# A change to a kernel

A Trainium2 kernel in raw Bass for eight cores. Each change is traced through the code before it is run; then its result is given, and at the end why.

## The inputs

From the reference program:

~~~python
kernel_name = 'mk_seq_preln_d1_jaxref_1024_888129'
def setup_inputs(seed: int = 0):
    np.random.seed(seed)
    _w = jnp.asarray
    def _L0_attn_setup():
        import jax, jax.numpy as jnp
        import numpy as np
        B, N, DIM = (2, 4096, 1024)
        H, DH, F = (16, 64, 256)
        key = jax.random.key(seed)
        ks = jax.random.split(key, 12)
        s = 1.0 / np.sqrt(DIM)
        inp = {'x': jax.random.normal(ks[0], (B, N, DIM), jnp.float32), 'Wq': jax.random.normal(ks[1], (DIM, H * DH), jnp.float32) * s, 'bq': jax.random.normal(ks[2], (H * DH,), jnp.float32) * 0.02, 'Wk': jax.random.normal(ks[3], (DIM, H * DH), jnp.float32) * s, 'bk': jax.random.normal(ks[4], (H * DH,), jnp.float32) * 0.02, 'Wv': jax.random.normal(ks[5], (DIM, H * DH), jnp.float32) * s, 'bv': jax.random.normal(ks[6], (H * DH,), jnp.float32) * 0.02, 'Wproj': jax.random.normal(ks[7], (H * DH, DIM), jnp.float32) * s, 'bproj': jax.random.normal(ks[8], (DIM,), jnp.float32) * 0.02, 'wq_feat': jax.random.normal(ks[9], (DH, F), jnp.float32) / np.sqrt(DH), 'wk_feat': jax.random.normal(ks[10], (DH, F), jnp.float32) / np.sqrt(DH)}
        return inp
    _L0_attn_in = _L0_attn_setup()
    def _L0_ffn_setup():
        import jax, jax.numpy as jnp
        import numpy as np
        D_MODEL = 1024
        D_FF = 4096
        NUM_EXPERTS = 8
        B, N = (16, 1024)
        key = jax.random.key(seed)
        ks = jax.random.split(key, 7)
        s_in = 1.0 / np.sqrt(D_MODEL)
        s_ff = 1.0 / np.sqrt(D_FF)
        return {'x': jax.random.normal(ks[0], (B, N, D_MODEL), dtype=jnp.float32), 'Wr': jax.random.uniform(ks[1], (D_MODEL, NUM_EXPERTS), jnp.float32, -s_in, s_in), 'br': jax.random.uniform(ks[2], (NUM_EXPERTS,), jnp.float32, -s_in, s_in), 'W1': jax.random.uniform(ks[3], (NUM_EXPERTS, D_MODEL, D_FF), jnp.float32, -s_in, s_in), 'b1': jax.random.uniform(ks[4], (NUM_EXPERTS, D_FF), jnp.float32, -s_in, s_in), 'W2': jax.random.uniform(ks[5], (NUM_EXPERTS, D_FF, D_MODEL), jnp.float32, -s_ff, s_ff), 'b2': jax.random.uniform(ks[6], (NUM_EXPERTS, D_MODEL), jnp.float32, -s_ff, s_ff)}
    _L0_ffn_in = _L0_ffn_setup()
    _d = {
        "L0_attn_x": _L0_attn_in["x"],
        "L0_attn_Wq": _L0_attn_in["Wq"],
        "L0_attn_bq": _L0_attn_in["bq"],
        "L0_attn_Wk": _L0_attn_in["Wk"],
        "L0_attn_bk": _L0_attn_in["bk"],
        "L0_attn_Wv": _L0_attn_in["Wv"],
        "L0_attn_bv": _L0_attn_in["bv"],
        "L0_attn_Wproj": _L0_attn_in["Wproj"],
        "L0_attn_bproj": _L0_attn_in["bproj"],
        "L0_attn_wq_feat": _L0_attn_in["wq_feat"],
        "L0_attn_wk_feat": _L0_attn_in["wk_feat"],
        "L0_ffn_Wr": _L0_ffn_in["Wr"],
        "L0_ffn_br": _L0_ffn_in["br"],
        "L0_ffn_W1": _L0_ffn_in["W1"],
        "L0_ffn_b1": _L0_ffn_in["b1"],
        "L0_ffn_W2": _L0_ffn_in["W2"],
        "L0_ffn_b2": _L0_ffn_in["b2"],
    }
    _x0 = _d["L0_attn_x"]
    _d["L0_attn_x"] = jax.random.normal(jax.random.fold_in(jax.random.key(seed), 1), (8, 8192, 1024), dtype=_x0.dtype)
    del _x0
    return _d
~~~

## The kernel

This version passes the check below.

~~~python
import contextlib
import numpy as np
import ml_dtypes
import concourse.bass as bass
import concourse.mybir as mybir
from concourse.bass_utils import run_bass_kernel_spmd
F32 = mybir.dt.float32
BF16 = mybir.dt.bfloat16
I32 = mybir.dt.int32
AF = mybir.ActivationFunctionType
ALU = mybir.AluOpType
AXX = mybir.AxisListType.X
N_CORES = 8
SEQ = 8192
D = 1024
H = 16
FD = 256
DFF = 4096
NEXP = 8
TG = 512
NG = SEQ // TG
NSUB = SEQ // 128
NU = 8 * NG
TC = 256
NCT = SEQ // TC
LAG_Q = 7
LAG_N = 2
LAG_P = 12
RING = 4
NSLOT = NU + LAG_P + 8
Y_ACT = range(52, 63)
KB = 1024
SMALL0 = 16512
MAIN0 = 20352
MAIN_END = MAIN0 + 204 * KB
W1_BLOCKS = [(0, 1), (1, 2), (2, 3), (3, 4), (4, 6), (6, 8),
             (8, 12), (12, 16), (16, 24), (24, 32)]
W2_BLOCKS = [(0, 8), (8, 18), (18, 25), (25, 32)]
TILES = [(0, 1), (2,)] + [(h, h + 1) for h in range(3, NCT - 1, 2)] + [(NCT - 1,)]
F1_ORDER = [(t, fc) for f0, f1e in W1_BLOCKS for t in range(2) for fc in range(f0, f1e)]
F1_ORDER += [(t, fc) for t in range(2, len(TILES)) for fc in range(32)]
F1_POS = {tf: i for i, tf in enumerate(F1_ORDER)}
F1_DONE = [max(F1_POS[(t, fc)] for fc in range(32)) + 1 for t in range(len(TILES))]
TILE_OF = {h: t for t, hs in enumerate(TILES) for h in hs}
def build_program():
    nc = bass.Bass("TRN2", target_bir_lowering=False)
    x_d = nc.dram_tensor("x", [SEQ, D], F32, kind="ExternalInput")
    wq_d = nc.dram_tensor("wq", [2, 128, 8, 512], F32, kind="ExternalInput")
    wk_d = nc.dram_tensor("wk", [2, 128, 8, 512], F32, kind="ExternalInput")
    wv_d = nc.dram_tensor("wv", [2, 128, 8, 512], F32, kind="ExternalInput")
    wp_d = nc.dram_tensor("wp", [2, 128, 8, 512], F32, kind="ExternalInput")
    bc_d = nc.dram_tensor("bcols", [128, 16], F32, kind="ExternalInput")
    bvr_d = nc.dram_tensor("bvrep", [128, D], F32, kind="ExternalInput")
    bpr_d = nc.dram_tensor("bprep", [128, D], F32, kind="ExternalInput")
    wqf_d = nc.dram_tensor("wqf", [128, FD], F32, kind="ExternalInput")
    wkf_d = nc.dram_tensor("wkf", [128, FD], F32, kind="ExternalInput")
    wr_d = nc.dram_tensor("wr", [128, 512], F32, kind="ExternalInput")
    rc_d = nc.dram_tensor("rconst", [128, 24], F32, kind="ExternalInput")
    w1_d = nc.dram_tensor("w1", [NEXP * 32, 128, D], F32, kind="ExternalInput")
    b1_d = nc.dram_tensor("b1", [NEXP * 32, 128], F32, kind="ExternalInput")
    w2_d = nc.dram_tensor("w2", [NEXP * DFF, D], F32, kind="ExternalInput")
    b2_d = nc.dram_tensor("b2", [NEXP * 32, 32], F32, kind="ExternalInput")
    eye_d = nc.dram_tensor("eyebf", [128, 128], BF16, kind="ExternalInput")
    out_d = nc.dram_tensor("out", [SEQ, D], F32, kind="ExternalOutput")
    x1_scr = nc.dram_tensor("x1scr", [SEQ, D], F32, kind="Internal")
    xn_scr = nc.dram_tensor("xnscr", [NG, 128, 8, TG], BF16, kind="Internal")
    y_scr = nc.dram_tensor("yscr", [SEQ, D], BF16, kind="Internal")
    ctx = contextlib.ExitStack()
    def at(name, shape, dt, off):
        return nc.alloc_sbuf_tensor_at(name, shape, dt, offset=off)
    small_at = [SMALL0]
    def small(name, shape, dt):
        n = 4 * int(np.prod(shape[1:]))
        t = at(name, shape, dt, small_at[0])
        small_at[0] += (n + 31) // 32 * 32
        assert small_at[0] <= MAIN0
        return t
    def main(name, shape, dt, kb):
        return at(name, shape, dt, MAIN0 + int(kb * KB))
    def sem(name):
        return ctx.enter_context(nc.semaphore(name))
    epscol = small("epscol", [128, 1], F32)
    seq128 = small("seq128", [128, 128], F32)
    part = small("part", [128, 1], F32)
    self32 = small("self32", [128, 136], F32)
    selb = small("selb", [128, 136], BF16)
    dsm = small("dsm", [128, 8], F32)
    rec = small("rec", [128, 8], F32)
    rc = small("rconst_s", [128, 24], F32)
    cand = small("cand", [128, 8], F32)
    smax = small("smax", [128, 1], F32)
    eseli = small("eseli", [128, 1], I32)
    b1selT = small("b1selT", [128, 32], F32)
    bcols = small("bcols_s", [128, 16], F32)
    bkc, bqc = bcols[:, 0:8], bcols[:, 8:16]
    warm = small("warm", [128, 1], F32)
    bst = small("bst", [128, 48], F32)
    mv = [small(f"mv{i}", [128, 8], F32) for i in range(2)]
    lnv = [small(f"lnv{i}", [128, 4], F32) for i in range(2)]
    rstd = [small(f"rstd{i}", [128, 4], F32) for i in range(2)]
    bsty = small("bsty", [128, 48], F32)
    mvy = small("mvy", [128, 8], F32)
    lnvy = small("lnvy", [128, 4], F32)
    rstdy = small("rstdy", [128, 4], F32)
    nmy = small("nmy", [128, 4], F32)
    nmry = small("nmry", [128, 4], F32)
    wk = main("wk_s", [128, 2, 8, 512], BF16, 0)
    wv = main("wv_s", [128, 2, 8, 512], BF16, 16)
    wq = main("wq_s", [128, 2, 8, 512], BF16, 32)
    wp = main("wp_s", [128, 2, 8, 512], BF16, 48)
    xnT = [main(f"xnT{i}", [128, 8, TG], BF16, 64 + 8 * i) for i in range(2)]
    kT = main("kT", [128, 8, TG], BF16, 80)
    v = [main(f"v{i}", [128, 4, H, 65], BF16, 88 + 8.125 * i) for i in range(2)]
    kp = [main(f"kp{i}", [128, 2, 1024], BF16, 104.25 + 4 * i) for i in range(2)]
    ctxacc = main("ctxacc", [128, 32, 65], F32, 112.25)
    xa = [main(f"xa{i}", [128, D], F32, 128.25 + 4 * i) for i in range(8)]
    xn = [main(f"xn{i}", [128, 4, D], BF16, 160.25 + 8 * i) for i in range(2)]
    bvrep = main("bvrep_s", [128, D], F32, 176.25)
    attk = [main(f"attk{i}", [128, 4, D], BF16, 8 * i) for i in range(2)]
    yacc = main("yacc", [128, D], F32, 122)
    attT = [main(f"attT{i}", [128, 8, TG], BF16, 16 + 8 * i) for i in range(2)]
    qT = main("qT", [128, 8, TG], BF16, 80)
    xb = [main(f"xb{i}", [128, D], F32, 88 + 4 * i) for i in range(8)]
    wr = main("wr_s", [128, 512], F32, 120)
    qp = [main(f"qp{i}", [128, 2048], BF16, 128.25 + 4 * i) for i in range(RING)]
    y = [main(f"y{i}", [128, D], BF16, 172.25 + 2 * i) for i in range(8)]
    b0 = 188.25
    eye = main("eye", [128, 128], BF16, b0)
    wqf = main("wqf_s", [128, FD], BF16, b0 + 0.25)
    wkf = main("wkf_s", [128, FD], BF16, b0 + 0.75)
    ctxT = main("ctxT", [128, 32, 65], BF16, b0 + 1.25)
    bprep = main("bprep_s", [128, D], F32, b0 + 7.25)
    dsb = main("dsb", [128, TG], F32, b0 + 11.25)
    w1 = main("w1_s", [128, 32, 8, 128], BF16, 0)
    yta = main("yta", [128, 8, 2 * TC], BF16, 64)
    ytb = main("ytb", [128, 8, TC], BF16, 72)
    x1c = [main(f"x1c{i}", [128, D], F32, 76 + 4 * i) for i in range(3)]
    b2rep = main("b2rep", [128, D], F32, 88)
    w2a = main("w2a", [128, 18, D], BF16, 92)
    w2b = main("w2b", [128, 14, D], BF16, 176)
    w2 = [w2a[:, i, :] for i in range(18)] + [w2b[:, i, :] for i in range(14)]
    hb = [main(f"hb{i}", [128, 32, TC], BF16, 128 + 16 * i) for i in range(3)]
    PF = [ctx.enter_context(nc.psum_tensor(f"pf{i}", [128, 1024], F32)) for i in range(2)]
    PK = ctx.enter_context(nc.psum_tensor("pk", [128, 512], F32))
    PV = ctx.enter_context(nc.psum_tensor("pv", [128, 512], F32))
    PN = ctx.enter_context(nc.psum_tensor("pn", [128, 1024], F32))
    PC, PT = PN[:, 0:512], PN[:, 512:1024]
    W_ALT = NU - LAG_P - LAG_Q + 1
    PTb = [b.bitcast(BF16) for b in (PT, PC, PF[1][:, 0:512], PF[1][:, 512:1024])]
    PNv = PN[:, :].rearrange("p (b c) -> p b c", c=512)[:, :, 0:260
                                                        ].rearrange("p b (k d) -> p b k d", d=65)
    PKV = [PK[:, :], PV[:, :]]
    P1 = [PF[0][:, 0:512], PF[0][:, 512:1024], PF[1][:, 0:512], PF[1][:, 512:1024]]
    P2 = [PK[:, :], PV[:, :], PC, PT]
    s_eye = sem("s_eye")
    s_bc = sem("s_bcols")
    s_bv = sem("s_bv")
    s_const = sem("s_const")
    s_wkf = sem("s_wkf")
    s_wqf = sem("s_wqf")
    s_wk = [sem(f"s_wk{i}") for i in range(2)]
    s_wv = [sem(f"s_wv{i}") for i in range(2)]
    s_wq = sem("s_wq")
    s_wp = sem("s_wp")
    s_ms = sem("s_memset")
    s_d = sem("s_dve_chain")
    s_xa = [sem(f"s_xa{i}") for i in range(8)]
    s_va = sem("s_va")
    s_ln = sem("s_ln")
    s_rstd = sem("s_rstd")
    s_aff = sem("s_aff")
    s_tp = sem("s_tp")
    s_tev = sem("s_tev")
    s_xtr = [sem(f"s_xtr{i}") for i in range(2)]
    s_xst = [sem(f"s_xst{i}") for i in range(2)]
    s_kmm = sem("s_kmm")
    s_kev = sem("s_kev")
    s_vmm = sem("s_vmm")
    s_vev = sem("s_vev")
    s_kf = sem("s_kf")
    s_kexp = sem("s_kexp")
    s_ctx = sem("s_ctx")
    s_cev = sem("s_cev")
    s_xnl = [sem(f"s_xnl{i}") for i in range(2)]
    s_qmm = sem("s_qmm")
    s_qev = sem("s_qev")
    s_qf = sem("s_qf")
    s_qexp = sem("s_qexp")
    s_n = sem("s_n")
    s_att = sem("s_att")
    s_atr = [sem(f"s_atr{i}") for i in range(4)]
    s_pr = sem("s_pr")
    s_xb = [sem(f"s_xb{i}") for i in range(8)]
    s_xbp = sem("s_xbp")
    s_x1 = sem("s_x1")
    s_x1st = [sem(f"s_x1st{i}") for i in range(8)]
    s_vy = sem("s_vy")
    s_rstdy = sem("s_rstdy")
    s_yd = sem("s_y_dve")
    s_ya = sem("s_y_act")
    s_nmr = sem("s_nmr")
    s_yacc = sem("s_yacc")
    s_ysm = sem("s_ysm")
    s_wr = sem("s_wr")
    s_yst = [sem(f"s_yst{i}") for i in range(8)]
    s_rdve = sem("s_router_dve")
    s_rpe = sem("s_router_pe")
    s_gb1 = sem("s_gb1")
    s_gb2 = sem("s_gb2")
    s_gw1 = [sem(f"s_gw1_{i}") for i in range(len(W1_BLOCKS))]
    s_gw2 = [sem(f"s_gw2_{i}") for i in range(4)]
    s_yta = sem("s_yta")
    s_ytb = sem("s_ytb")
    s_x1c = [sem(f"s_x1c{i}") for i in range(3)]
    s_f1 = sem("s_f1")
    s_hev = sem("s_hev")
    s_f2 = sem("s_f2")
    s_oc = sem("s_oc")
    s_ost = [sem(f"s_ost{i}") for i in range(3)]
    N_CONST = 2
    def p_bank(w):
        return PK[:, :] if w >= W_ALT and w % 2 == 1 else PV[:, :]
    def wait_y(eng, n):
        if n in Y_ACT:
            eng.wait_ge(s_ya, n - Y_ACT[0] + 1)
        elif n < Y_ACT[0]:
            eng.wait_ge(s_yd, n + 1)
        else:
            eng.wait_ge(s_yd, n + 1 - len(Y_ACT))
    def sp_prog(sp):
        def load_xa(n):
            if n >= 8:
                sp.wait_ge(s_aff, n - 7)
            sp.dma_start(out=xa[n % 8][:, :], in_=x_d[n * 128:(n + 1) * 128, :]
                         ).then_inc(s_xa[n % 8], 16)
        def load_xn(g):
            sp.wait_ge(s_xst[g % 2], 16 * (NG // 2))
            if g < 2:
                sp.wait_ge(s_vmm, 8 * (NG - 1 + g))
            else:
                sp.wait_ge(s_qmm, 8 * (g - 1))
            sp.dma_start(out=xnT[g % 2][:, :, :], in_=xn_scr[g]).then_inc(s_xnl[g % 2], 16)
        sp.dma_start(out=eye[:, :], in_=eye_d[:, :]).then_inc(s_eye, 16)
        for n in range(4):
            load_xa(n)
        sp.dma_start(out=bcols[:, :], in_=bc_d[:, :]).then_inc(s_bc, 16)
        sp.wait_ge(s_wk[0], 16)
        sp.dma_start(out=bvrep[:, :], in_=bvr_d[:, :]).then_inc(s_bv, 16)
        for n in range(4, 8):
            load_xa(n)
        sp.wait_ge(s_wv[1], 16)
        for n in range(8, 16):
            load_xa(n)
        sp.dma_start(out=bprep[:, :], in_=bpr_d[:, :]).then_inc(s_const, 16)
        sp.dma_start(out=rc[:, :], in_=rc_d[:, :]).then_inc(s_const, 16)
        for g in range(NG):
            if 4 <= g + 2 < NG:
                for s in range(4):
                    load_xa(4 * (g + 2) + s)
            if g < 2:
                sp.wait_ge(s_tev, 8 * (g + 1))
            else:
                for s in range(4):
                    sp.wait_ge(s_aff, 4 * g + s + 1)
                    if s == 0:
                        sp.wait_ge(s_kmm, 8 * (g - 1))
                        sp.wait_ge(s_vmm, 8 * (g - 1))
                        sp.wait_ge(s_xst[g % 2], 16 * (g // 2))
                    sp.dma_start_transpose(out=xnT[g % 2][:, :, s * 128:(s + 1) * 128],
                                           in_=xn[g % 2][:, s, :]).then_inc(s_xtr[g % 2], 16)
                sp.wait_ge(s_xtr[g % 2], 64 * (g // 2))
            sp.dma_start(out=xn_scr[g], in_=xnT[g % 2][:, :, :]).then_inc(s_xst[g % 2], 16)
        load_xn(0)
        load_xn(1)
        for u in range(NSLOT + 1):
            if u % 8 == 1 and 2 <= (u + 15) // 8 < NG:
                load_xn((u + 15) // 8)
            if u % 2 == 1 and 0 <= (u - LAG_P + 8) // 2 < NSUB:
                n = (u - LAG_P + 8) // 2
                if n < 8:
                    sp.wait_ge(s_cev, NU)
                    sp.wait_ge(s_qf, 2 * (u - 2))
                else:
                    wait_y(sp, n - 8)
                    sp.wait_ge(s_x1st[n % 8], 16 * (n // 8))
                sp.dma_start(out=xb[n % 8][:, :], in_=x_d[n * 128:(n + 1) * 128, :]
                             ).then_inc(s_xb[n % 8], 16)
            if u >= 10 and (u - 10) % 8 < 4 and (u - 10) // 8 < NG:
                g, s = (u - 10) // 8, (u - 10) % 8
                sp.wait_ge(s_att, 8 * (g + 1))
                if g >= 2:
                    sp.wait_ge(s_pr, 8 * (g - 1))
                sp.dma_start_transpose(out=attT[g % 2][:, :, s * 128:(s + 1) * 128],
                                       in_=attk[g % 2][:, s, :]).then_inc(s_atr[s], 16)
            if u % 2 == 0 and 0 <= (u - LAG_P - 2) // 2 < NSUB:
                n = (u - LAG_P - 2) // 2
                sp.wait_ge(s_x1, 2 * n + 2)
                sp.dma_start(out=x1_scr[n * 128:(n + 1) * 128, :], in_=xb[n % 8][:, :]
                             ).then_inc(s_x1st[n % 8], 16)
            w = u - LAG_P - 6
            if w >= 0 and w % 4 < 2 and w // 4 < NSUB // 2:
                n = 2 * (w // 4) + w % 4
                wait_y(sp, n)
                sp.dma_start(out=y_scr[n * 128:(n + 1) * 128, :], in_=y[n % 8][:, :]
                             ).then_inc(s_yst[n % 8], 16)
            if u == 3:
                sp.wait_ge(s_cev, NU)
                sp.dma_start(out=wr[:, :], in_=wr_d[:, :]).then_inc(s_wr, 16)
            if u in (NU - 9, NU - 8, NU - 1):
                t = (NU - 9, NU - 8, NU - 1).index(u)
                sp.wait_ge(s_qmm, NU if t == 2 else NU - 8)
                load_yt(sp, t, t)
        sp.wait_ge(s_gw1[5], 16)
        for n in range(3):
            load_x1(sp, n)
        for h in range(NCT):
            if h == 0:
                sp.wait_ge(s_f1, F1_DONE[1])
                load_yt(sp, 3, 0)
                load_yt(sp, 4, 1)
                load_yt(sp, NCT - 1, 2)
            elif h == 3 or (h % 2 == 0 and 4 <= h < NCT - 4):
                a = h + 3 - h % 2
                sp.wait_ge(s_f1, F1_DONE[TILE_OF[a] - 1])
                load_yt(sp, a, 0)
                load_yt(sp, a + 1, 1)
            for n in (2 * h, 2 * h + 1):
                sp.wait_ge(s_oc, 2 * n + 2)
                sp.dma_start(out=out_d[n * 128:(n + 1) * 128, :], in_=x1c[n % 3][:, :]
                             ).then_inc(s_ost[n % 3], 16)
                if n + 3 < NSUB:
                    sp.wait_ge(s_ost[n % 3], 16 * (n // 3 + 1))
                    load_x1(sp, n + 3)
        for i in range(3):
            sp.wait_ge(s_ost[i], 16 * len(range(i, NSUB, 3)))
    def load_yt(sp, h, i):
        for n in (2 * h, 2 * h + 1):
            sp.wait_ge(s_yst[n % 8], 16 * (n // 8 + 1))
        if i == 2:
            sp.dma_start_transpose(out=ytb[:, :, :], in_=y_scr[h * TC:(h + 1) * TC, :]
                                   ).then_inc(s_ytb, 16)
        else:
            sp.dma_start_transpose(out=yta[:, :, i * TC:(i + 1) * TC],
                                   in_=y_scr[h * TC:(h + 1) * TC, :]).then_inc(s_yta, 16)
    def load_x1(sp, n):
        sp.wait_ge(s_x1st[n % 8], 16 * (n // 8 + 1))
        sp.dma_start(out=x1c[n % 3][:, :], in_=x1_scr[n * 128:(n + 1) * 128, :]
                     ).then_inc(s_x1c[n % 3], 16)
    def act_prog(act):
        n_ln = [0]
        def rstd_of(s_var, n_var, var, ln, out, s_out):
            act.wait_ge(s_var, n_var)
            act.activation(ln, var, AF.Ln, bias=epscol[:, :], scale=1.0).then_inc(s_ln, 1)
            n_ln[0] += 1
            act.wait_ge(s_ln, n_ln[0])
            act.activation(out, ln, AF.Exp, bias=0.0, scale=-0.5).then_inc(s_out, 1)
        def rstd_0(s):
            rstd_of(s_va, s + 1, mv[0][:, 2 * s + 1:2 * s + 2], lnv[0][:, s:s + 1],
                    rstd[0][:, s:s + 1],
                    s_rstd)
        def rstd_a(g):
            rstd_of(s_va, 4 * (g + 1), mv[g % 2][:, 1:8:2], lnv[g % 2][:, 0:4],
                    rstd[g % 2][:, 0:4], s_rstd)
        def rstd_y(j):
            s = 2 * (j % 2)
            rstd_of(s_vy, 2 * (j + 1), mvy[:, 2 * s + 1:2 * s + 4:2], lnvy[:, s:s + 2],
                    rstdy[:, s:s + 2], s_rstdy)
        def rstd_y1(n):
            s = n % 4
            rstd_of(s_vy, n + 1, mvy[:, 2 * s + 1:2 * s + 2], lnvy[:, s:s + 1],
                    rstdy[:, s:s + 1], s_rstdy)
        def apply_y(n):
            s = n % 4
            c = 2 * (n - Y_ACT[0])
            act.activation(nmy[:, s:s + 1], mvy[:, 2 * s:2 * s + 1], AF.Copy, bias=0.0,
                           scale=-1.0).then_inc(s_nmr, 1)
            act.wait_ge(s_rstdy, n // 2 + 1 + n // (NSUB - 1))
            act.wait_ge(s_nmr, c + 1)
            act.activation(nmry[:, s:s + 1], nmy[:, s:s + 1], AF.Identity, bias=0.0,
                           scale=rstdy[:, s:s + 1]).then_inc(s_nmr, 1)
            act.wait_ge(s_nmr, c + 2)
            act.wait_ge(s_yacc, n - 7)
            act.wait_ge(s_yst[n % 8], 16 * (n // 8))
            act.activation(y[n % 8][:, :], xb[n % 8][:, :], AF.Identity,
                           bias=nmry[:, s:s + 1], scale=rstdy[:, s:s + 1]).then_inc(s_ya, 1)
        def t_ev(g, p):
            n, s, half = 8 * g + p, p // 2, p % 2
            act.wait_ge(s_tp, n + 1)
            act.activation(xnT[g][:, 4 * half:4 * half + 4, s * 128:(s + 1) * 128],
                           PTb[n % 4][:, 0:512].rearrange("p (c t) -> p c t", t=128),
                           AF.Copy).then_inc(s_tev, 1)
        def k_ev(g, p):
            act.wait_ge(s_kmm, 8 * g + p + 1)
            act.activation(kT[:, p, :], PKV[p % 2] if g == 0 else PK[:, :], AF.Identity, bias=bkc[:, p:p + 1], scale=1.0
                           ).then_inc(s_kev, 1)
        def k_exp(g, p):
            n = 8 * g + p
            for par in range(2):
                act.wait_ge(s_kf, 2 * n + par + 1)
                if par == 0 and n >= 2:
                    act.wait_ge(s_ctx, n - 1)
                act.activation(kp[p % 2][:, par, :], PF[par][:, :], AF.Exp).then_inc(s_kexp, 1)
        def q_ev(n):
            act.wait_ge(s_qmm, n + 1)
            act.activation(qT[:, n % 8, :], PK[:, :], AF.Identity,
                           bias=bqc[:, n % 8:n % 8 + 1], scale=1.0).then_inc(s_qev, 1)
        def q_exp(u, fc):
            act.wait_ge(s_qf, 2 * u + fc + 1)
            if fc == 0 and u >= RING:
                act.wait_ge(s_n, u - RING + 1)
            act.activation(qp[u % RING][:, fc * 1024:(fc + 1) * 1024], PF[fc][:, :], AF.Exp
                           ).then_inc(s_qexp, 1)
        act.wait_ge(s_ms, 1)
        act.activation(warm[:, :], epscol[:, :], AF.Ln, bias=epscol[:, :], scale=1.0)
        rstd_0(0)
        for s in range(1, 4):
            rstd_0(s)
            t_ev(0, 2 * s - 2)
            t_ev(0, 2 * s - 1)
        t_ev(0, 6)
        t_ev(0, 7)
        act.wait_ge(s_bc, 16)
        for p in range(8):
            k_ev(0, p)
        for s in range(4):
            rstd_of(s_va, 5 + s, mv[1][:, 2 * s + 1:2 * s + 2], lnv[1][:, s:s + 1],
                    rstd[1][:, s:s + 1], s_rstd)
        for p in range(8):
            t_ev(1, p)
        for g in range(NG):
            for p in range(8):
                if g == 0 and p == 1:
                    rstd_a(2)
                k_exp(g, p)
                if g + 1 < NG:
                    k_ev(g + 1, p)
                elif p >= 1:
                    if p == 1:
                        act.wait_ge(s_const, 16 * N_CONST)
                    q_ev(p - 1)
                if p == 4 and g + 3 < NG:
                    rstd_a(g + 3)
        for u in range(NSLOT + 1):
            if u + LAG_Q < NU:
                q_ev(u + LAG_Q)
            if u < NU:
                q_exp(u, 0)
                q_exp(u, 1)
            w = u - LAG_P - 4
            if w == NU - 4:
                rstd_y1(NSUB - 2)
                apply_y(NSUB - 2)
                rstd_y1(NSUB - 1)
            elif w >= 0 and w % 4 == 0 and w < NU:
                rstd_y(w // 4)
                for n in (w // 2, w // 2 + 1):
                    if n in Y_ACT:
                        apply_y(n)
        act.wait_ge(s_gb1, 16)
        for n, (t, fc) in enumerate(F1_ORDER):
            act.wait_ge(s_f1, n + 1)
            for i, h in enumerate(TILES[t]):
                i_h = act.activation(hb[h % 3][:, fc, :], P1[n % 4][:, i * TC:(i + 1) * TC],
                                     AF.Relu, bias=b1selT[:, fc:fc + 1], scale=1.0)
            i_h.then_inc(s_hev, 1)
    def dve_prog(dve):
        n_d = [0]
        def mark(ins):
            n_d[0] += 1
            ins.then_inc(s_d, 1)
            return n_d[0]
        def stats_a(g, s):
            n = 4 * g + s
            dve.wait_ge(s_xa[n % 8], 16 * (n // 8 + 1))
            b = 12 * s
            dve.bn_stats(bst[:, b:b + 6], xa[n % 8][:, 0:512])
            c = mark(dve.bn_stats(bst[:, b + 6:b + 12], xa[n % 8][:, 512:1024]))
            dve.wait_ge(s_d, c)
            dve.bn_aggr(mv[g % 2][:, 2 * s:2 * s + 2],
                        bst[:, b:b + 12].rearrange("p (a b) -> p a b", b=6)
                        ).then_inc(s_va, 1)
        def apply_a(g, s):
            n = 4 * g + s
            if g < 2:
                dve.wait_ge(s_rstd, 4 * g + s + 1)
            elif s == 0:
                dve.wait_ge(s_rstd, g + 7)
            if g in (2, 3):
                dve.wait_ge(s_tp, 8 * (g - 2) + 2 * s + 2)
            elif g >= 4 and s == 0:
                dve.wait_ge(s_xtr[g % 2], 64 * (g // 2 - 1))
            dve.tensor_scalar(xn[g % 2][:, s, :], xa[n % 8][:, :],
                              mv[g % 2][:, 2 * s:2 * s + 1], rstd[g % 2][:, s:s + 1], ALU.subtract, ALU.mult).then_inc(s_aff, 1)
        def c_acc(g, p):
            src = PC[:, 0:260].rearrange("p (a b) -> p a b", b=65)
            dst = ctxacc[:, 4 * p:4 * p + 4, :]
            dve.wait_ge(s_ctx, 8 * g + p + 1)
            if g == 0:
                dve.tensor_copy(dst, src).then_inc(s_cev, 1)
            else:
                dve.wait_ge(s_cev, 8 * (g - 1) + p + 1)
                if g < NG - 1:
                    dve.tensor_tensor(dst, src, dst, ALU.add).then_inc(s_cev, 1)
                else:
                    dve.tensor_tensor(ctxT[:, 4 * p:4 * p + 4, :], src, dst, ALU.add
                                      ).then_inc(s_cev, 1)
        def v_ev(g, p):
            s, half = p % 4, p // 4
            if g == 0 and p == 0:
                dve.wait_ge(s_bv, 16)
            dve.wait_ge(s_vmm, 8 * g + p + 1)
            dve.tensor_tensor(v[g % 2][:, s, half * 8:half * 8 + 8, 0:64],
                              (PKV[p % 2] if g == 0 else PV[:, :])
                              .rearrange("p (a b) -> p a b", b=64),
                              bvrep[:, half * 512:half * 512 + 512]
                              .rearrange("p (a b) -> p a b", b=64), ALU.add).then_inc(s_vev, 1)
        def att(n):
            g, p = n // 8, n % 8
            dve.wait_ge(s_n, n + 1)
            c = mark(dve.tensor_scalar(dsm[:, :].rearrange("p (b k) -> p b k", k=4),
                                       PNv[:, :, :, 64], 1e-6, None, ALU.add))
            dve.wait_ge(s_d, c)
            c = mark(dve.reciprocal(rec[:, :], dsm[:, :]))
            dve.wait_ge(s_d, c)
            if p == 0 and g >= 2:
                for s in range(4):
                    dve.wait_ge(s_atr[s], 16 * (g - 1))
            dve.tensor_tensor(attk[g % 2][:, :, p * 128:(p + 1) * 128]
                              .rearrange("p s (b d) -> p b s d", d=64),
                              PNv[:, :, :, 0:64],
                              rec[:, :].rearrange("p (b k) -> p b k", k=4).unsqueeze(3)
                              .to_broadcast([128, 2, 4, 64]), ALU.mult).then_inc(s_att, 1)
        def x1_ev(w):
            n, half = w // 2, w % 2
            dve.wait_ge(s_pr, w + 1)
            if half == 0:
                dve.wait_ge(s_xbp, n + 1)
            dst = xb[n % 8][:, half * 512:half * 512 + 512]
            dve.tensor_tensor(dst, p_bank(w), dst, ALU.add).then_inc(s_x1, 1)
        def stats_y(w):
            n, half = w // 2, w % 2
            s = n % 4
            b = 12 * s
            dve.wait_ge(s_x1, w + 1)
            c = mark(dve.bn_stats(bsty[:, b + 6 * half:b + 6 * half + 6],
                                  xb[n % 8][:, half * 512:half * 512 + 512]))
            if half == 1:
                dve.wait_ge(s_d, c)
                if n >= 4:
                    dve.wait_ge(s_rstdy, (n - 4) // 2 + 1)
                if n - 4 in Y_ACT:
                    dve.wait_ge(s_nmr, 2 * (n - 4 - Y_ACT[0]) + 1)
                dve.bn_aggr(mvy[:, 2 * s:2 * s + 2],
                            bsty[:, b:b + 12].rearrange("p (a b) -> p a b", b=6)
                            ).then_inc(s_vy, 1)
        def apply_y(n):
            s = n % 4
            dve.wait_ge(s_rstdy, n // 2 + 1 + n // (NSUB - 1))
            if n >= 8:
                dve.wait_ge(s_yacc, n - 7)
                dve.wait_ge(s_yst[n % 8], 16 * (n // 8))
            dve.tensor_scalar(y[n % 8][:, :], xb[n % 8][:, :], mvy[:, 2 * s:2 * s + 1],
                              rstdy[:, s:s + 1], ALU.subtract, ALU.mult).then_inc(s_yd, 1)
        dve.memset(epscol[:, :], 1e-5).then_inc(s_ms, 1)
        for i in range(2):
            dve.memset(v[i][:, :, :, 64:65], 1.0).then_inc(s_ms, 1)
        dve.memset(seq128[:, :], float(SEQ)).then_inc(s_ms, 1)
        for t in (self32, selb):
            dve.memset(t[:, 0:8], 0.0).then_inc(s_ms, 1)
            dve.memset(t[:, 8:16], 1.0).then_inc(s_ms, 1)
            dve.memset(t[:, 16:136], 0.0).then_inc(s_ms, 1)
        stats_a(0, 0)
        for s in range(1, 4):
            stats_a(0, s)
            apply_a(0, s - 1)
        apply_a(0, 3)
        v_ev(0, 0)
        for s in range(4):
            v_ev(0, s + 1)
            stats_a(1, s)
            if s >= 1:
                apply_a(1, s - 1)
        v_ev(0, 5)
        apply_a(1, 3)
        v_ev(0, 6)
        v_ev(0, 7)
        for s in range(4):
            stats_a(2, s)
        for g in range(NG):
            for p in range(8):
                if p > 0:
                    c_acc(g, p - 1)
                elif g > 0:
                    c_acc(g - 1, 7)
                if g + 1 < NG:
                    v_ev(g + 1, p)
                if g == 0 and 1 <= p < 5:
                    apply_a(2, p - 1)
                if g + 3 < NG:
                    if p < 4:
                        stats_a(g + 3, p)
                    else:
                        apply_a(g + 3, p - 4)
        for u in range(NSLOT + 1):
            if u == 0:
                c_acc(NG - 1, 7)
            if 0 <= u - LAG_N < NU:
                att(u - LAG_N)
            if 0 <= u - LAG_P < NU:
                x1_ev(u - LAG_P)
                stats_y(u - LAG_P)
            w = u - LAG_P - 5
            if w >= 0 and w % 4 < 2 and w // 4 < NSUB // 2:
                n = 2 * (w // 4) + w % 4
                if n not in Y_ACT:
                    apply_y(n)
        dve.wait_ge(s_wr, 16)
        dve.wait_ge(s_ysm, 1)
        dve.scalar_tensor_tensor(dsb[:, :], PT, 1.0, wr[:, :], ALU.mult,
                                 ALU.mult, accum_out=part[:, :]).then_inc(s_rdve, 1)
        dve.wait_ge(s_rpe, 1)
        c = mark(dve.reduce_max(smax[:, :], PF[0][:, 0:8], axis=AXX))
        dve.wait_ge(s_d, c)
        c = mark(dve.scalar_tensor_tensor(cand[:, :], PF[0][:, 0:8], smax[:, :], rc[:, 8:16],
                                          ALU.is_ge, ALU.mult))
        dve.wait_ge(s_d, c)
        dve.reduce_max(eseli[:, :], cand[:, :], axis=AXX).then_inc(s_rdve, 1)
        dve.wait_ge(s_gb2, 16)
        for n in range(NSUB):
            xt = x1c[n % 3]
            dve.wait_ge(s_x1c[n % 3], 16 * (n // 3 + 1))
            c = mark(dve.tensor_tensor(xt[:, :], xt[:, :], b2rep[:, :], ALU.add))
            dve.wait_ge(s_d, c)
            for half in range(2):
                dve.wait_ge(s_f2, 2 * n + half + 1)
                dst = xt[:, half * 512:half * 512 + 512]
                dve.tensor_tensor(dst, (P1 if n // 2 == 1 else P2)[2 * (n % 2) + half], dst, ALU.add).then_inc(s_oc, 1)
    def pe_prog(pe):
        def t_a(g, p):
            n, s, half = 8 * g + p, p // 2, p % 2
            if half == 0:
                pe.wait_ge(s_aff, 4 * g + s + 1)
            if n >= 4:
                pe.wait_ge(s_tev, n - 3)
            for c in range(4):
                c0 = (4 * half + c) * 128
                i_t = pe.transpose(PTb[n % 4][:, c * 128:(c + 1) * 128],
                                   xn[g % 2][:, s, c0:c0 + 128], eye[:, :])
            i_t.then_inc(s_tp, 1)
        def k_proj(g, p):
            if p == 0 and g < 2:
                pe.wait_ge(s_tev, 8 * (g + 1))
            elif p == 0:
                pe.wait_ge(s_xtr[g % 2], 64 * (g // 2))
            if g == 0:
                if p >= 2:
                    pe.wait_ge(s_kev, p - 1)
            elif g == 1 and p == 0:
                pe.wait_ge(s_vev, 8)
            else:
                pe.wait_ge(s_kev, 8 * g + p)
            if g == 0 and p % 4 == 0:
                pe.wait_ge(s_wk[p // 4], 16)
            for dc in range(8):
                i_k = pe.matmul(PKV[p % 2] if g == 0 else PK[:, :],
                                wk[:, p // 4, dc, (p % 4) * 128:(p % 4) * 128 + 128],
                                xnT[g % 2][:, dc, :], start=(dc == 0), stop=(dc == 7))
            i_k.then_inc(s_kmm, 1)
        def v_proj(g, p):
            s, half = p % 4, p // 4
            if g == 0 and s == 0:
                pe.wait_ge(s_wv[half], 16)
            if g == 0 and p < 2:
                pe.wait_ge(s_kev, 7 + p)
            elif g == 0:
                pe.wait_ge(s_vev, p - 1)
            else:
                pe.wait_ge(s_vev, 8 * g + p)
            for dc in range(8):
                i_v = pe.matmul(PKV[p % 2] if g == 0 else PV[:, :], xnT[g % 2][:, dc, s * 128:(s + 1) * 128],
                                wv[:, half, dc, :],
                                start=(dc == 0), stop=(dc == 7))
            i_v.then_inc(s_vmm, 1)
        def k_feat(g, p):
            n = 8 * g + p
            pe.wait_ge(s_kev, n + 1)
            if n >= 1:
                pe.wait_ge(s_kexp, 2 * n)
            for s in range(4):
                for par in range(2):
                    i_f = pe.matmul(PF[par][:, s * 256:(s + 1) * 256],
                                    kT[64 * par:64 * par + 64, p, s * 128:(s + 1) * 128],
                                    wkf[64 * par:64 * par + 64, :], start=True, stop=True)
                    if s == 3:
                        i_f.then_inc(s_kf, 1)
        def k_ctx(g, p):
            n = 8 * g + p
            pe.wait_ge(s_kexp, 2 * n + 2)
            if p == 0:
                pe.wait_ge(s_vev, 8 * (g + 1))
            if n >= 1:
                pe.wait_ge(s_cev, n)
            for i in range(4):
                par, fc = i // 2, i % 2
                for s in range(4):
                    f0 = s * 256 + fc * 128
                    i_c = pe.matmul(PC[:, 65 * i:65 * i + 65],
                                    kp[p % 2][:, par, f0:f0 + 128],
                                    v[g % 2][:, s, 2 * p + par, :],
                                    start=(s == 0), stop=(s == 3))
            i_c.then_inc(s_ctx, 1)
        def q_proj(n):
            g, p = n // 8, n % 8
            if p == 0:
                pe.wait_ge(s_xnl[g % 2], 16 * (g // 2 + 1))
            if n == 0:
                pe.wait_ge(s_wq, 16)
                pe.wait_ge(s_kev, NU)
            else:
                pe.wait_ge(s_qev, n)
            for dc in range(8):
                i_q = pe.matmul(PK[:, :], wq[:, p // 4, dc, (p % 4) * 128:(p % 4) * 128 + 128],
                                xnT[g % 2][:, dc, :], start=(dc == 0), stop=(dc == 7))
            i_q.then_inc(s_qmm, 1)
        def q_feat(u):
            pe.wait_ge(s_qev, u + 1)
            for fc in range(2):
                if u >= 1:
                    pe.wait_ge(s_qexp, 2 * u - 1 + fc)
                elif fc == 0:
                    pe.wait_ge(s_kexp, 2 * NU)
                for par in range(2):
                    i_f = pe.matmul(PF[fc][:, par * 512:(par + 1) * 512],
                                    wqf[64 * par:64 * par + 64, fc * 128:(fc + 1) * 128],
                                    qT[64 * par:64 * par + 64, u % 8, :], start=True, stop=True)
                i_f.then_inc(s_qf, 1)
        def num(n):
            p = n % 8
            pe.wait_ge(s_cev, NU)
            if n >= 1:
                pe.wait_ge(s_att, n)
            pe.wait_ge(s_qexp, 2 * n + 2)
            for par in range(2):
                for s in range(4):
                    c0 = par * 512 + s * 65
                    for fc in range(2):
                        f0 = fc * 1024 + par * 512 + s * 128
                        i_n = pe.matmul(PN[:, c0:c0 + 65], qp[n % RING][:, f0:f0 + 128],
                                        ctxT[:, 4 * p + 2 * par + fc, :],
                                        start=(fc == 0), stop=(fc == 1))
            i_n.then_inc(s_n, 1)
        def proj(w):
            g, s, half = w // 8, (w % 8) // 2, w % 2
            if half == 0:
                pe.wait_ge(s_atr[s], 16 * (g + 1))
            if w == 0:
                pe.wait_ge(s_wp, 16)
                pe.wait_ge(s_vev, NU)
            elif w > W_ALT + 1:
                pe.wait_ge(s_x1, w - 1)
            elif w >= W_ALT and w % 2 == 1:
                pe.wait_ge(s_qev, NU)
            else:
                pe.wait_ge(s_x1, w)
            for dc in range(8):
                i_p = pe.matmul(p_bank(w), attT[g % 2][:, dc, s * 128:(s + 1) * 128],
                                wp[:, half, dc, :],
                                start=(dc == 0), stop=(dc == 7))
            i_p.then_inc(s_pr, 1)
        def y_sum0():
            pe.wait_ge(s_yacc, NSUB - 8)
            for half in range(2):
                pe.matmul(PT, self32[:, 8 - 8 * half:136 - 8 * half],
                          yacc[:, half * 512:half * 512 + 512], start=False, stop=False)
        def y_sum(n):
            if n == NSUB - 8:
                pe.wait_ge(s_ms, 10)
                pe.wait_ge(s_att, NU)
            wait_y(pe, n)
            for half in range(2):
                i_s = pe.matmul(PT, selb[:, 8 - 8 * half:136 - 8 * half],
                                y[n % 8][:, half * 512:half * 512 + 512],
                                start=(n == NSUB - 8 and half == 0),
                                stop=(n == NSUB - 1 and half == 1))
            if n == NSUB - 1:
                i_s.then_inc(s_ysm, 1)
        pe.wait_ge(s_eye, 16)
        for p in range(8):
            t_a(0, p)
        for p in range(8):
            k_proj(0, p)
        for p in range(8):
            v_proj(0, p)
            if p >= 4:
                t_a(1, 2 * p - 8)
                t_a(1, 2 * p - 7)
        pe.wait_ge(s_tev, 16)
        pe.wait_ge(s_wkf, 16)
        pe.wait_ge(s_ms, 3)
        for g in range(NG):
            for p in range(8):
                k_feat(g, p)
                if g + 1 < NG:
                    k_proj(g + 1, p)
                elif p >= 1:
                    q_proj(p - 1)
                if p > 0:
                    k_ctx(g, p - 1)
                elif g > 0:
                    k_ctx(g - 1, 7)
                if g + 1 < NG:
                    v_proj(g + 1, p)
        pe.wait_ge(s_wqf, 16)
        for u in range(NSLOT):
            if 0 <= u - LAG_N < NU:
                num(u - LAG_N)
            if 0 <= u - LAG_P < NU:
                proj(u - LAG_P)
            if u + LAG_Q < NU:
                q_proj(u + LAG_Q)
            if u == 0:
                k_ctx(NG - 1, 7)
            if u < NU:
                q_feat(u)
            if u - LAG_P in (NU - 5, NU - 1):
                n = NSUB - 8 if u - LAG_P == NU - 5 else NSUB - 6
                y_sum(n)
                y_sum(n + 1)
        y_sum0()
        for n in range(NSUB - 4, NSUB):
            y_sum(n)
        pe.wait_ge(s_const, 16 * N_CONST)
        pe.matmul(PF[0][:, 0:8], seq128[:, :], rc[:, 0:8], start=True, stop=False)
        pe.wait_ge(s_rdve, 1)
        pe.matmul(PF[0][:, 0:8], part[:, 0:1].to_broadcast([128, 128]), rc[:, 16:24],
                  start=False, stop=True).then_inc(s_rpe, 1)
        pe.wait_ge(s_x1, NU)
        for i in range(60):
            pe.matmul(PV[:, 0:128], selb[:, 0:128], selb[:, 8:136], start=True, stop=True)
        def f1(t, fc):
            n = F1_POS[(t, fc)]
            if n >= 4:
                pe.wait_ge(s_hev, n - 3)
            yt = yta if len(TILES[t]) == 2 else ytb
            for dc in range(8):
                i_f = pe.matmul(P1[n % 4][:, 0:TC * len(TILES[t])], w1[:, fc, dc, :],
                                yt[:, dc, :], start=(dc == 0), stop=(dc == 7))
            i_f.then_inc(s_f1, 1)
        def f2(h, k, fc0, fc1):
            st, half = k // 2, k % 2
            for fc in range(fc0, fc1):
                i_f = pe.matmul(P1[k] if h == 1 else P2[k], hb[h % 3][:, fc, st * 128:(st + 1) * 128],
                                w2[fc][:, half * 512:half * 512 + 512],
                                start=(fc == 0), stop=(fc == 31))
            if fc1 == 32:
                i_f.then_inc(s_f2, 1)
        for b, (f0, f1e) in enumerate(W1_BLOCKS):
            pe.wait_ge(s_gw1[b], 16)
            for t in range(2):
                if b == 0 and t == 0:
                    pe.wait_ge(s_yta, 32)
                elif b == 0:
                    pe.wait_ge(s_ytb, 16)
                for fc in range(f0, f1e):
                    f1(t, fc)
        pe.wait_ge(s_hev, F1_DONE[0])
        for q, (f0, f1e) in enumerate(W2_BLOCKS):
            pe.wait_ge(s_gw2[q], 16)
            for h in range(2):
                if q == 0 and h == 1:
                    pe.wait_ge(s_hev, F1_DONE[1])
                for k in range(4):
                    f2(h, k, f0, f1e)
        for h in range(2, NCT):
            pe.wait_ge(s_hev, F1_DONE[TILE_OF[h]])
            for k in range(4):
                pe.wait_ge(s_oc, k + 1 if h == 2 else 4 * (h - 1) + k + 1)
                f2(h, k, 0, 32)
            if h == 2:
                pe.wait_ge(s_oc, 8)
                pe.wait_ge(s_yta, 64)
                for fc in range(32):
                    f1(2, fc)
            if h % 2 == 1 and h + 2 < NCT:
                t = TILE_OF[h + 2]
                if len(TILES[t]) == 2:
                    pe.wait_ge(s_yta, 32 * t)
                else:
                    pe.wait_ge(s_ytb, 32)
                for fc in range(32):
                    f1(t, fc)
    def pool_prog(pool):
        def y_add(n):
            wait_y(pool, n)
            if n == 0:
                pool.tensor_copy(yacc[:, :], y[0][:, :]).then_inc(s_yacc, 1)
            else:
                pool.wait_ge(s_yacc, n)
                pool.tensor_tensor(yacc[:, :], yacc[:, :], y[n % 8][:, :], ALU.add
                                   ).then_inc(s_yacc, 1)
        pool.wait_ge(s_xa[0], 16)
        for i in range(2):
            pool.dma_start(out=wk[:, i, :, :], in_=wk_d[i]).then_inc(s_wk[i], 16)
        pool.dma_start(out=wkf[:, :], in_=wkf_d[:, :]).then_inc(s_wkf, 16)
        for i in range(2):
            pool.dma_start(out=wv[:, i, :, :], in_=wv_d[i]).then_inc(s_wv[i], 16)
        pool.dma_start(out=wqf[:, :], in_=wqf_d[:, :]).then_inc(s_wqf, 16)
        pool.wait_ge(s_kmm, 32)
        pool.dma_start(out=wq[:, :, :, :], in_=wq_d.rearrange("i p d c -> p i d c")).then_inc(s_wq, 16)
        pool.wait_ge(s_kmm, 48)
        pool.dma_start(out=wp[:, :, :, :], in_=wp_d.rearrange("i p d c -> p i d c")).then_inc(s_wp, 16)
        pool.wait_ge(s_const, 16 * N_CONST)
        pool.wait_ge(s_kmm, NU)
        for n in range(NSUB):
            pool.wait_ge(s_xb[n % 8], 16 * (n // 8 + 1))
            pool.tensor_tensor(xb[n % 8][:, :], xb[n % 8][:, :], bprep[:, :], ALU.add
                               ).then_inc(s_xbp, 1)
            if n >= 8:
                y_add(n - 8)
        pool.wait_ge(s_rdve, 2)
        r = pool.value_load(eseli[0:1, 0:1])
        for b, (f0, f1e) in enumerate(W1_BLOCKS):
            pool.dma_start(out=w1[:, f0:f1e, :, :],
                           in_=w1_d[bass.ds(r + f0, f1e - f0), :, :]
                           .rearrange("f p (d c) -> p f d c", c=128)).then_inc(s_gw1[b], 16)
            if b == 0:
                pool.dma_start(out=b1selT[:, :],
                               in_=b1_d[bass.ds(r, 32), :].rearrange("a (b f) -> (a b) f", f=32)
                               ).then_inc(s_gb1, 16)
        for i in range(8):
            pool.wait_ge(s_x1st[i], 16 * (NSUB // 8))
        pool.dma_start(out=b2rep[:, :],
                       in_=b2_d[bass.ds(r, 32), :].rearrange("a b -> (a b)")
                       .unsqueeze(0).partition_broadcast(128)
                       ).then_inc(s_gb2, 16)
        for i in range(8):
            pool.wait_ge(s_yst[i], 16 * (NSUB // 8))
        w2_src = w2_d.rearrange("(k p) c -> p k c", p=128)
        for q, (f0, f1e) in enumerate(W2_BLOCKS):
            dst = w2a[:, f0:f1e, :] if f1e <= 18 else w2b[:, f0 - 18:f1e - 18, :]
            pool.dma_start(out=dst, in_=w2_src[:, bass.ds(r + f0, f1e - f0), :]
                           ).then_inc(s_gw2[q], 16)
    with nc.Block() as block:
        block.sync(sp_prog)
        block.scalar(act_prog)
        block.vector(dve_prog)
        block.tensor(pe_prog)
        block.gpsimd(pool_prog)
    ctx.close()
    return nc
_NC_CACHE = {}
def _get_nc():
    if "nc" not in _NC_CACHE:
        _NC_CACHE["nc"] = build_program()
    return _NC_CACHE["nc"]
def _stage_inputs(L0_attn_x, L0_attn_Wq, L0_attn_bq, L0_attn_Wk, L0_attn_bk, L0_attn_Wv,
                  L0_attn_bv, L0_attn_Wproj, L0_attn_bproj, L0_attn_wq_feat,
                  L0_attn_wk_feat, L0_ffn_Wr, L0_ffn_br, L0_ffn_W1, L0_ffn_b1,
                  L0_ffn_W2, L0_ffn_b2):
    f32 = np.float32
    def c(a):
        return np.ascontiguousarray(np.asarray(a, dtype=f32))
    def rows(a):
        return np.ascontiguousarray(np.broadcast_to(c(a).reshape(1, -1), (128, a.size)))
    x = c(L0_attn_x)
    wqf = np.ascontiguousarray(np.concatenate([c(L0_attn_wq_feat)] * 2, axis=0))
    wkf = np.ascontiguousarray(np.concatenate([c(L0_attn_wk_feat)] * 2, axis=0))
    eyebf = np.eye(128, dtype=np.float32).astype(ml_dtypes.bfloat16)
    wrt = c(L0_ffn_Wr).T
    wr = np.zeros((128, 512), dtype=f32)
    wr[0:NEXP] = wrt[:, 0:512]
    wr[NEXP:2 * NEXP] = wrt[:, 512:1024]
    rconst = np.zeros((128, 24), dtype=f32)
    rconst[0, 0:8] = c(L0_ffn_br)
    rconst[:, 8:16] = 32.0 * (7.0 - np.arange(8, dtype=f32))[None, :]
    for j in range(2):
        rconst[NEXP * j:NEXP * (j + 1), 16:24] = np.eye(NEXP, dtype=f32)
    def halves(a):
        return np.ascontiguousarray(c(a).reshape(8, 128, 2, 512).transpose(2, 1, 0, 3))
    common = {
        "wq": halves(L0_attn_Wq), "wk": halves(L0_attn_Wk), "wv": halves(L0_attn_Wv),
        "wp": halves(L0_attn_Wproj), "bcols": np.ascontiguousarray(np.concatenate(
            [c(L0_attn_bk).reshape(8, 128).T, c(L0_attn_bq).reshape(8, 128).T], axis=1)),
        "bvrep": rows(L0_attn_bv), "bprep": rows(L0_attn_bproj),
        "wqf": wqf, "wkf": wkf, "wr": wr, "rconst": rconst,
        "w1": np.ascontiguousarray(c(L0_ffn_W1)[::-1].reshape(NEXP, 8, 128, 32, 128)
                                   .transpose(0, 3, 2, 1, 4)).reshape(NEXP * 32, 128, D),
        "b1": np.ascontiguousarray(c(L0_ffn_b1)[::-1].reshape(NEXP, 32, 128).transpose(0, 2, 1)
                                   ).reshape(NEXP * 32, 128),
        "w2": np.ascontiguousarray(c(L0_ffn_W2)[::-1]).reshape(NEXP * DFF, D),
        "b2": np.ascontiguousarray(c(L0_ffn_b2)[::-1]).reshape(NEXP * 32, 32),
        "eyebf": eyebf,
    }
    in_maps = []
    for core in range(N_CORES):
        m = dict(common)
        m["x"] = np.ascontiguousarray(x[core])
        in_maps.append(m)
    return in_maps
def kernel(**inputs):
    nc = _get_nc()
    in_maps = _stage_inputs(**inputs)
    res = run_bass_kernel_spmd(nc, in_maps, core_ids=list(range(N_CORES)))
    out = np.stack([np.asarray(r["out"], dtype=np.float32) for r in res.results], axis=0)
    return out
~~~

## The check

Each version is built for the chip and then run in the instruction-level simulator with its race detector on. The run must end, and the outputs must be finite and agree with the reference within bounds. A version can fail by a data race, a semaphore race, a deadlock, NaN or inf, wrong values, a read of memory that it has not written, or a refusal by the build. The simulator fills memory that was never written with NaN and refuses most reads of bytes that still belong to an earlier tile.

## Change 1, to the kernel above

~~~diff
--- before.py
+++ after.py
@@ -28,7 +28,7 @@
 LAG_P = 12
 RING = 4
 NSLOT = NU + LAG_P + 8
-Y_ACT = range(52, 63)
+Y_ACT = range(56, 63)
 KB = 1024
 SMALL0 = 16512
 MAIN0 = 20352
@@ -285,13 +285,11 @@
                     sp.wait_ge(s_x1st[n % 8], 16 * (n // 8))
                 sp.dma_start(out=xb[n % 8][:, :], in_=x_d[n * 128:(n + 1) * 128, :]
                              ).then_inc(s_xb[n % 8], 16)
-            if u >= 10 and (u - 10) % 8 < 4 and (u - 10) // 8 < NG:
-                g, s = (u - 10) // 8, (u - 10) % 8
-                sp.wait_ge(s_att, 8 * (g + 1))
-                if g >= 2:
-                    sp.wait_ge(s_pr, 8 * (g - 1))
-                sp.dma_start_transpose(out=attT[g % 2][:, :, s * 128:(s + 1) * 128],
-                                       in_=attk[g % 2][:, s, :]).then_inc(s_atr[s], 16)
+            if 10 <= u < NU + 2 and (u - 10) % 8 < 4:
+                tr_att(sp, (u - 10) // 8, (u - 10) % 8)
+            elif u == NU + 2:
+                for s in range(4):
+                    tr_att(sp, NG - 1, s)
             if u % 2 == 0 and 0 <= (u - LAG_P - 2) // 2 < NSUB:
                 n = (u - LAG_P - 2) // 2
                 sp.wait_ge(s_x1, 2 * n + 2)
@@ -333,6 +331,12 @@
                     load_x1(sp, n + 3)
         for i in range(3):
             sp.wait_ge(s_ost[i], 16 * len(range(i, NSUB, 3)))
+    def tr_att(sp, g, s):
+        sp.wait_ge(s_att, 8 * (g + 1))
+        if g >= 1:
+            sp.wait_ge(s_pr, 8 * (g - 1) + 2 * s + 1)
+        sp.dma_start_transpose(out=attT[g % 2][:, :, s * 128:(s + 1) * 128],
+                               in_=attk[g % 2][:, s, :]).then_inc(s_atr[s], 16)
     def load_yt(sp, h, i):
         for n in (2 * h, 2 * h + 1):
             sp.wait_ge(s_yst[n % 8], 16 * (n // 8 + 1))
~~~

### Trace

1. The hunks.
- Hunk 1: `Y_ACT` goes from `range(52, 63)` to `range(56, 63)`. It touches `wait_y`, both `apply_y`, `stats_y`, semaphores `s_ya`, `s_yd`, `s_nmr`, and buffers `y`, `mvy`, `rstdy`.
- Hunk 2: the inline transpose of `attk` into `attT` becomes calls of `tr_att`; group 15 is issued whole at `u == NU + 2`. It touches the SP order, `s_att`, `s_pr`, `s_atr[s]`.
- Hunk 3: `tr_att` waits `s_pr >= 8 * (g - 1) + 2 * s + 1` for `g >= 1`, in place of `8 * (g - 1)` for `g >= 2`.

2. Constants: NG = 16, NU = 128, NSUB = 64, LAG_P = 12, W_ALT = 110.

3. Hunk 2, coverage. `10 <= u < 130` with `(u - 10) % 8 < 4` gives g = 0 at u = 10..13, g = 7 at u = 66..69, g = 14 at u = 122..125. At u = 130 the `elif` issues g = 15, s = 0..3. Every `s_atr[s]` still gets 16 increments of 16, so `pe.wait_ge(s_atr[s], 16 * (g + 1))` can be met.

4. Hunk 3, data order. Can the transpose overwrite `attT[g % 2]` too early? Its previous readers are `proj(w)` of group g - 2, w up to 8(g - 1) - 1, complete at `s_pr = 8(g - 1)`. The new threshold is at least 8(g - 1) + 1, so that is closed. The source `attk[g % 2]` is covered by the unchanged `sp.wait_ge(s_att, 8 * (g + 1))`.

5. Hunk 3, semaphore counting. The threshold means `proj(8(g - 1) + 2s)` has finished; that is the `half == 0` matmul which waited on `s_atr[s] >= 16g`. The DVE wait `s_atr[s] >= 16 * (g - 1)` in `att(8g)` precedes `s_att = 8(g + 1)`, which the transpose for group g waits on, and the increment for group g - 1 itself is the only one beyond it that could be in flight: that wait needs group g - 2 only, value 16(g - 1).

6. That last point needs checking: can group g - 1's increment of `s_atr[s]` pass the DVE wait at 16(g - 1)? `tr_att(g - 1, s)` waits `s_att >= 8g`, i.e. `att(8g - 1)`, and `att(8g)` holds the wait afterwards. The wait is `wait_ge` on a rising count, and group g - 1's DMA on `s_atr[s]` now starts only after PE has seen 16(g - 1) in full through `s_pr`. So the count cannot be filled by a mix of two transfers. The Trainium skill, DMA: Bandwidth & Descriptors, warns of exactly that mix when two DMAs in flight share a semaphore; the new wait excludes it.

7. Deadlock through `s_pr`, middle groups. SP issues (g, s) at u = 10 + 8g + s. The needed `proj(8(g - 1) + 2s)` sits in PE slot 8g + 4 + 2s. For g = 1: s = 0 needs w = 0 (PE slot 12, SP slot 18); s = 3 needs w = 6 (PE slot 18, SP slot 21). What does PE need from SP up to slot 8g + 10?
- `s_atr` of group g - 1: issued at SP slots 8g + 2..8g + 5.
- `q_proj(8g + 16)` at PE slot 8g + 9 needs `load_xn(g + 2)`, issued where `(u + 15) // 8 = g + 2`, u = 8g + 1.
- `proj(w)` waits `s_x1 >= w`, so `x1_ev(w - 1)` and `xb` load n up to 4g - 2; load n is issued at u = 2n + 5 = 8g + 1.
All lie before SP slot 8g + 10. The `s_att` wait needs `num(8g + 7)` in PE slot 8g + 9, as before. DVE in those slots runs `apply_y(n)` at slot 17 + 4(n // 2) + n % 2, waiting `s_yst` for store n - 8 at SP slot 2 + 4(n // 2) + n % 2, fifteen slots earlier. No cycle forms.

8. Group 15 at SP slot 130. s = 3 waits `s_pr >= 119`, `proj(118)` in PE slot 130. It waits `s_x1 >= 117`, so `x1_ev(116)` in DVE slot 128, n = 58, `xb` load at u = 121. `s_att >= 128` needs `att(127)` in DVE slot 129, after DVE slot 128. Moving s = 1..3 forward places them before the `xb` load n = 63 (u = 131), the `x1_scr` stores n = 58, 59 (u = 130, 132) and the `y_scr` stores n = 56, 57 (u = 130, 131). None of those is needed by PE slot 130 or DVE slot 129. The transposes stay on the SP queue, so there is still one transposing stream.

9. Hunk 1, counts in `wait_y`. n = 55 waits `s_yd >= 56`; n = 56 waits `s_ya >= 1`; n = 62 waits `s_ya >= 7`; n = 63 waits `s_yd >= 64 - 7 = 57`. DVE applies n = 0..55 and 63: 57 increments in order. ACT applies 56..61 in the loop (w = 112, 116, 120) and 62 at `w == NU - 4`: 7 increments. `s_nmr`: `c = 2 * (n - 56)`, and `stats_y` for n = 60 waits `2 * 0 + 1`, for n = 63 waits 7. These follow `Y_ACT[0]` and agree.

10. n = 52..55 move to DVE, slots 121, 122, 125, 126. Waits for n = 52: `s_rstdy >= 27` (`rstd_y(26)`, ACT slot 120, needing `s_vy >= 54`, `stats_y(107)` in DVE slot 119), `s_yacc >= 45`, `s_yst[4] >= 96` (store 44, SP slot 106). Pool runs `y_add(44)` after `xb` load 52 (u = 109). All are earlier. For n = 55, `y_add(47)` follows load 55 at u = 115.

11. Does `mvy` get overwritten before the DVE read? Slot s = 0 is read by `apply_y(52)` in DVE slot 121 and rewritten by `bn_aggr` for n = 56 in slot 125; n = 55 is read in slot 126, rewritten for n = 59 in slot 131. Between reader and writer on the same queue lie several `s_d` waits on later instructions, among them `dve.wait_ge(s_d, c)` before `bn_aggr`. The PSUM page of the Trainium skill states the VectorE queue is strict FIFO.

12. Does ACT overwrite `rstdy` early? `rstd_y(28)` writes `rstdy[:, 0:2]` after `s_vy >= 58`, from `bn_aggr` n = 57 in DVE slot 127, after `apply_y(52)` and `apply_y(53)`. `rstd_y(29)` waits `s_vy >= 60`, slot 131, after slots 125 and 126. Both close through `s_vy`.

13. The ACT waits dropped with `apply_y(52..55)` guarded `y[4..7]` and now stand in the DVE version. `apply_y(56)` on ACT keeps `s_yacc >= 49` and `s_yst[0] >= 112`; `y_add(48)` follows load 56 (u = 117), store 48 is at SP slot 114. `y_sum(56)` in PE slot 135 waits `s_ya >= 1`; `apply_y(56)` needs `stats_y(115)`, hence `proj(115)` in PE slot 127. Load n = 60..63 waits `wait_y(52..55)` at u = 125..131: n = 55 needs DVE slot 126, before SP slot 131.

14. Weighing. No fault follows from the steps. The riskiest new access is the earlier group 15 transpose into `attT[1]`, closed by `sp.wait_ge(s_pr, 8 * (g - 1) + 2 * s + 1)` with `sp.wait_ge(s_att, 8 * (g + 1))`; next comes the DVE read of `rstdy` for n = 52..55, closed by `s_vy`. The version is expected to pass.

Verdict before the run: it passes the check (chance of passing: 90 in 100).

### Result

The version failed with a data race.

~~~text
RaceCondition: Single-core race (core 0)
WRITE(hb2_137) without proper synchronization with prior op READ(y1_113) that updates s_yst1 to 128, but this WRITE only waited on s_yst1 >= 112. The prior op is SDMA packets on HWDGE queue of SP (qSPDynamicHW) engines 0,1,2,3,4,5,6,7,8,9,10,11,12,13,14,15 (#405 on engine 0).
Prior Instruction I-1129 :  SP DMACopy out=[dt.bfloat16@yscr_set+7471104:[[1024, 128], [1, 1024]]] in=[dt.bfloat16@y1_113_set:[[1024, 128], [1, 1024]]] queue=qSPDynamicHW mode=Copy oob_is_err=True cce_op=AluOpType.bypass single_packet=False ant_dge_precooked=True  update:S[s_yst1]+=16
Current Instruction I-3828 : ACT Activation out=[dt.bfloat16@hb2_137_set+7168:[[8192, 128], [1, 256]]] in=[dt.float32@pf0_set:[[1024, 128], [1, 256]], dt.float32@b1selT_54_set+28:[[32, 128], [1, 1]], 1, 0] func=ActivationFunctionType.Relu  update:S[s_hev]++1
~~~

## Trying a fix

The write is ACT's Relu into hb[2], fc = 28 (7168 = 28 * 256). It covers KB 174 to 174.5; y[1] starts at 174.25. The read is SP's store of n = 57 (7471104 = 57 * 128 * 1024), the eighth on s_yst[1], hence 128. ACT's 112 comes from apply_y(57). In the passing order that store, SP slot 131, preceded the group 15 transposes s = 2, 3 in slots 132, 133. Within one ring a later write follows an earlier read, so PE's s_atr waits covered the store. The line "elif u == NU + 2:" puts all four transposes in slot 130, and that cover is gone. In the fix ACT therefore waits for the full count itself. Store 56 of y[0], also under hb[2], rests only on xb load 63 behind it, so it gets the same wait. Buffers y[2] to y[7] lie under w2b, where Pool waits already.

~~~diff
--- before.py
+++ after.py
@@ -462,4 +462,6 @@
                         apply_y(n)
         act.wait_ge(s_gb1, 16)
+        for i in range(2):
+            act.wait_ge(s_yst[i], 16 * (NSUB // 8))
         for n, (t, fc) in enumerate(F1_ORDER):
             act.wait_ge(s_f1, n + 1)
~~~

Both waits stand before every hb write and ask for 128, the final total of eight stores on each semaphore, so no partial or later increment can meet them. SP issues stores 56 and 57 in slots 130 and 131, before its wait on s_gw1[5], and they need nothing from ACT's Relu loop, so no deadlock follows. What remains is another access that relied on the late transposes; the other y buffers and xb have Pool waits before reuse. Chance of passing: 90 in 100.

The patched version passed the check.

The run confirms that ordering stores 56 and 57 before the Relu loop clears the reported race and that no other failure follows; the patched version was not run on a chip. The patch cures the fault and keeps the whole change. It gives up a possible overlap: Relus into `hb[0]` and `hb[1]` wait too, though neither lies over `y[0]` or `y[1]`. The wait on `s_yst[0]` was not tested alone.

## Why change 1 failed

The deciding rule is about one ring, that is one queue of one DMA engine: a later packet's write comes after an earlier packet's read. The Trainium skill, DMA: Bandwidth & Descriptors, states that a later descriptor's completion shows that an earlier one has finished reading, but not that it has finished writing. It helps a third engine only where a completion wait on the later DMA reaches it. Before the change that chain ran from `s_atr` through `proj` to `f1` and `s_f1`. No run isolates it. Nothing in the changed program orders the store's read before that Relu on a chip either; whether the two would meet there was not tried.

The trace in hindsight. Step 8 stood on the spot. It listed the stores that the transposes now precede, "the `y_scr` stores n = 56, 57 (u = 130, 131)", and closed with "None of those is needed by PE slot 130 or DVE slot 129." That is true, but it tests only for deadlock. It left open what the old position of the transposes had ordered.

No step visited the address map, where `hb` at `128 + 16 * i` meets `y` at `172.25 + 2 * i`. Listing the waits for `s_yst[1] >= 128` finds only Pool's, placed after the `w1` DMAs are issued, and `load_yt` for h = 28. Neither precedes the Relu of tile 1.

Step 14's "No fault follows from the steps" and its ranking were wrong: the transpose into `attT[1]` was itself safe, and the fault lay in a store whose own lines the change never touched. The patched version passed, so the runs showed no second fault.

To carry over. When a DMA is moved earlier on its queue, list the DMAs it used to follow; for each source buffer whose address a later phase reuses, find the completion wait, on that DMA or on a later one in the same rings, that reaches the later writer.
